# Rescheduling of the attention-output round trip through DRAM: the store and load order on the sync queue, the combine steps, and the tail across two blocks

A Trainium2 kernel in raw Bass, reviewed for correctness before it was run.

## The reference

~~~python
import numpy as np
import jax
import jax.numpy as jnp
def _softmax(x, axis=-1):
    return jax.nn.softmax(x, axis=axis)
def _gelu(x):
    return jax.nn.gelu(x, approximate=True)
def _silu(x):
    return jax.nn.silu(x)
def _sigmoid(x):
    return jax.nn.sigmoid(x)
def _layernorm(x, axis=-1, eps=1e-05):
    m = jnp.mean(x, axis=axis, keepdims=True)
    v = jnp.var(x, axis=axis, keepdims=True)
    return (x - m) / jnp.sqrt(v + eps)
def _scatter_add(tgt, idx, src, axis=0):
    return tgt.at[idx].add(src)
def _segment_sum(src, seg, n):
    return jax.ops.segment_sum(src, seg, n)
kernel_name = 'mk_perceiver_d1_seqx_r4_711486'
def setup_inputs(seed: int=0):
    np.random.seed(seed)
    _w = jnp.asarray
    def _rec_inputs():
        import jax
        import jax.numpy as jnp
        _rk = jax.random.key(seed)
        x = -7.109e-05 + 0.9999 * jax.random.normal(jax.random.fold_in(_rk, 1), (1, 256, 1024), jnp.float32)
        _lenS = 256 - jax.random.randint(jax.random.fold_in(_rk, 7), (1,), 0, max(1, 256 // 4) + 1, jnp.int32)
        _lenS2 = 4096 - jax.random.randint(jax.random.fold_in(_rk, 8), (1,), 0, max(1, 4096 // 4) + 1, jnp.int32)
        _ctx_4096P = jax.random.normal(jax.random.fold_in(_rk, 11), (1, 16, 1024), jnp.float32)
        _ctx_4096c = jax.random.dirichlet(jax.random.fold_in(_rk, 511), 0.3 * jnp.ones((16,), jnp.float32), (1, 4096))
        _ctx_4096t = jnp.einsum('bsk,bkd->bsd', _ctx_4096c, _ctx_4096P)
        _ctx_4096t = _ctx_4096t * jax.lax.rsqrt(jnp.mean(jnp.square(_ctx_4096t)) + 1e-12) * 0.953939
        ctx_4096 = -2.6191e-05 + 0.999952 * (_ctx_4096t + 0.3 * jax.random.normal(jax.random.fold_in(_rk, 611), (1, 4096, 1024), jnp.float32))
        return (x, ctx_4096)
    x, ctx_4096 = _rec_inputs()
    def _L0_xattn_setup():
        import jax, jax.numpy as jnp
        import numpy as np
        TEXT_DIM = 1024
        FEATURE_DIM = 1024
        def _xavier_uniform(key, shape):
            fan_in, fan_out = (shape[1], shape[0])
            limit = float(np.sqrt(6.0 / (fan_in + fan_out)))
            return jax.random.uniform(key, shape, jnp.float32, -limit, limit)
        key = jax.random.key(seed)
        k1, k2, k3, k4 = jax.random.split(key, 4)
        text = jax.random.normal(k1, (8, 512, TEXT_DIM), jnp.float32)
        features = jax.random.normal(k2, (8, 144, FEATURE_DIM), jnp.float32)
        Wq = _xavier_uniform(k3, (FEATURE_DIM, TEXT_DIM))
        bq = jnp.zeros((FEATURE_DIM,), jnp.float32)
        Wk = _xavier_uniform(k4, (FEATURE_DIM, FEATURE_DIM))
        bk = jnp.zeros((FEATURE_DIM,), jnp.float32)
        return {'text': text, 'features': features, 'Wq': Wq, 'bq': bq, 'Wk': Wk, 'bk': bk}
    _L0_xattn_all = _L0_xattn_setup()
    _L0_xattn_in = {k: v for k, v in _L0_xattn_all.items() if k in ('Wq', 'bq', 'Wk', 'bk')}
    del _L0_xattn_all
    def _L0_attn_setup():
        import jax, jax.numpy as jnp
        import numpy as np
        D_MODEL, N_HEADS, LATENT, ROPE = (1024, 128, 128, 64)
        HEAD_DIM = D_MODEL // N_HEADS
        B, S = (2, 256)
        key = jax.random.key(seed)
        ks = jax.random.split(key, 9)
        def w(k, i, o):
            return jax.random.normal(k, (i, o), dtype=jnp.float32) * (1.0 / np.sqrt(i))
        return {'x': jax.random.normal(ks[0], (B, S, D_MODEL), dtype=jnp.float32), 'Wq_down': w(ks[1], D_MODEL, LATENT), 'Wq_up': w(ks[2], LATENT, N_HEADS * HEAD_DIM), 'Wq_rope': w(ks[3], D_MODEL, N_HEADS * ROPE), 'Wkv_down': w(ks[4], D_MODEL, LATENT), 'Wk_up': w(ks[5], LATENT, N_HEADS * HEAD_DIM), 'Wv_up': w(ks[6], LATENT, N_HEADS * HEAD_DIM), 'Wk_rope': w(ks[7], D_MODEL, ROPE), 'Wo': w(ks[8], N_HEADS * HEAD_DIM, D_MODEL)}
    _L0_attn_all = _L0_attn_setup()
    _L0_attn_in = {k: v for k, v in _L0_attn_all.items() if k in ('Wq_down', 'Wq_up', 'Wq_rope', 'Wkv_down', 'Wk_up', 'Wv_up', 'Wk_rope', 'Wo')}
    del _L0_attn_all
    def _L0_ffn_setup():
        import jax, jax.numpy as jnp
        import numpy as np
        THRESHOLD = 3.0
        def _ste_quant_rows(a):
            scale = jnp.max(jnp.abs(a), axis=-1, keepdims=True) / 127.0
            scale = jnp.maximum(scale, 1e-08)
            q = jnp.clip(jnp.round(a / scale), -127.0, 127.0) * scale
            return a + jax.lax.stop_gradient(q - a)
        def _linear8bit(x, W, b):
            col_max = jnp.max(jnp.abs(x), axis=tuple(range(x.ndim - 1)))
            outlier = col_max > THRESHOLD
            x_in = jnp.where(outlier, 0.0, x)
            x_out = jnp.where(outlier, x, 0.0)
            y = _ste_quant_rows(x_in) @ _ste_quant_rows(W).T
            y = y + x_out @ W.T + b
            return y
        key = jax.random.key(seed)
        k1, k2, k3, k4, k5 = jax.random.split(key, 5)
        dim1, dim2 = (1024, 4096)
        x = jax.random.normal(k1, (4, 512, dim1), dtype=jnp.float32)
        W1 = jax.random.normal(k2, (dim2, dim1), dtype=jnp.float32) * 0.02
        b1 = jax.random.normal(k3, (dim2,), dtype=jnp.float32) * 0.01
        W2 = jax.random.normal(k4, (dim1, dim2), dtype=jnp.float32) * 0.02
        b2 = jax.random.normal(k5, (dim1,), dtype=jnp.float32) * 0.01
        return {'x': x, 'W1': W1, 'b1': b1, 'W2': W2, 'b2': b2}
    _L0_ffn_all = _L0_ffn_setup()
    _L0_ffn_in = {k: v for k, v in _L0_ffn_all.items() if k in ('W1', 'b1', 'W2', 'b2')}
    del _L0_ffn_all
    return {'x': x, 'ctx_4096': ctx_4096, 'L0_xattn_Wq': _L0_xattn_in['Wq'], 'L0_xattn_bq': _L0_xattn_in['bq'], 'L0_xattn_Wk': _L0_xattn_in['Wk'], 'L0_xattn_bk': _L0_xattn_in['bk'], 'L0_attn_Wq_down': _L0_attn_in['Wq_down'], 'L0_attn_Wq_up': _L0_attn_in['Wq_up'], 'L0_attn_Wq_rope': _L0_attn_in['Wq_rope'], 'L0_attn_Wkv_down': _L0_attn_in['Wkv_down'], 'L0_attn_Wk_up': _L0_attn_in['Wk_up'], 'L0_attn_Wv_up': _L0_attn_in['Wv_up'], 'L0_attn_Wk_rope': _L0_attn_in['Wk_rope'], 'L0_attn_Wo': _L0_attn_in['Wo'], 'L0_ffn_W1': _L0_ffn_in['W1'], 'L0_ffn_b1': _L0_ffn_in['b1'], 'L0_ffn_W2': _L0_ffn_in['W2'], 'L0_ffn_b2': _L0_ffn_in['b2']}
def reference(x, ctx_4096, L0_xattn_Wq, L0_xattn_bq, L0_xattn_Wk, L0_xattn_bk, L0_attn_Wq_down, L0_attn_Wq_up, L0_attn_Wq_rope, L0_attn_Wkv_down, L0_attn_Wk_up, L0_attn_Wv_up, L0_attn_Wk_rope, L0_attn_Wo, L0_ffn_W1, L0_ffn_b1, L0_ffn_W2, L0_ffn_b2):
    import jax
    import jax.numpy as jnp
    def _L0_xattn_ref(text, features, Wq, bq, Wk, bk):
        import jax, jax.numpy as jnp
        import numpy as np
        TEXT_DIM = 1024
        FEATURE_DIM = 1024
        def _xavier_uniform(key, shape):
            fan_in, fan_out = (shape[1], shape[0])
            limit = float(np.sqrt(6.0 / (fan_in + fan_out)))
            return jax.random.uniform(key, shape, jnp.float32, -limit, limit)
        Q = jnp.einsum('btx,dx->btd', text, Wq) + bq
        K = jnp.einsum('bpx,dx->bpd', features, Wk) + bk
        scale = 1.0 / jnp.sqrt(jnp.asarray(K.shape[-1], K.dtype))
        scores = jnp.einsum('btd,bpd->btp', Q, K) * scale
        attn = jax.nn.softmax(scores, axis=-1)
        attended = jnp.einsum('btp,bpd->btd', attn, features)
        return attended
    def _L0_attn_ref(x, Wq_down, Wq_up, Wq_rope, Wkv_down, Wk_up, Wv_up, Wk_rope, Wo):
        import jax, jax.numpy as jnp
        import numpy as np
        D_MODEL, N_HEADS, LATENT, ROPE = (1024, 128, 128, 64)
        HEAD_DIM = D_MODEL // N_HEADS
        B, S = (2, 256)
        b, s, _ = x.shape
        c_q = x @ Wq_down
        c_kv = x @ Wkv_down
        q_c = (c_q @ Wq_up).reshape(b, s, N_HEADS, HEAD_DIM)
        q_r = (x @ Wq_rope).reshape(b, s, N_HEADS, ROPE)
        k_c = (c_kv @ Wk_up).reshape(b, s, N_HEADS, HEAD_DIM)
        v_c = (c_kv @ Wv_up).reshape(b, s, N_HEADS, HEAD_DIM)
        k_r = x @ Wk_rope
        scale = jnp.asarray((HEAD_DIM + ROPE) ** 0.5, x.dtype)
        scores = (jnp.einsum('bqhd,bkhd->bhqk', q_c, k_c) + jnp.einsum('bqhd,bkd->bhqk', q_r, k_r)) / scale
        attn = jax.nn.softmax(scores, axis=-1)
        out = jnp.einsum('bhqk,bkhd->bqhd', attn, v_c)
        out = out.reshape(b, s, N_HEADS * HEAD_DIM)
        return out @ Wo
    def _L0_ffn_ref(x, W1, b1, W2, b2):
        import jax, jax.numpy as jnp
        import numpy as np
        THRESHOLD = 3.0
        def _ste_quant_rows(a):
            scale = jnp.max(jnp.abs(a), axis=-1, keepdims=True) / 127.0
            scale = jnp.maximum(scale, 1e-08)
            q = jnp.clip(jnp.round(a / scale), -127.0, 127.0) * scale
            return a + jax.lax.stop_gradient(q - a)
        def _linear8bit(x, W, b):
            col_max = jnp.max(jnp.abs(x), axis=tuple(range(x.ndim - 1)))
            outlier = col_max > THRESHOLD
            x_in = jnp.where(outlier, 0.0, x)
            x_out = jnp.where(outlier, x, 0.0)
            y = _ste_quant_rows(x_in) @ _ste_quant_rows(W).T
            y = y + x_out @ W.T + b
            return y
        h = _linear8bit(x, W1, b1)
        return _linear8bit(h, W2, b2)
    x = x + _L0_xattn_ref(_layernorm(x, axis=-1), ctx_4096, L0_xattn_Wq, L0_xattn_bq, L0_xattn_Wk, L0_xattn_bk)
    x = x + _L0_attn_ref(_layernorm(x, axis=-1), L0_attn_Wq_down, L0_attn_Wq_up, L0_attn_Wq_rope, L0_attn_Wkv_down, L0_attn_Wk_up, L0_attn_Wv_up, L0_attn_Wk_rope, L0_attn_Wo)
    x = x + _L0_ffn_ref(_layernorm(x, axis=-1), L0_ffn_W1, L0_ffn_b1, L0_ffn_W2, L0_ffn_b2)
    return x
_drawn_inputs = setup_inputs
def setup_inputs(seed=0):
    import zlib
    import numpy as np
    out = dict(_drawn_inputs(seed))
    spreads = {'L0_xattn_bq': (0.0, 0.311), 'L0_xattn_bk': (0.0, 0.8)}
    factors = {'L0_ffn_b1': 5.951, 'L0_ffn_b2': 8.0}
    for name, (base, spread) in spreads.items():
        noise = np.random.default_rng([zlib.crc32(name.encode()), seed]).standard_normal(out[name].shape)
        drawn = base * np.exp(spread * noise) if base else spread * noise
        out[name] = jnp.asarray(drawn.astype(out[name].dtype))
    for name, factor in factors.items():
        out[name] = (out[name] * factor).astype(out[name].dtype)
    return out
~~~

## The kernel before

This version passed the check below.

Parts that the change does not touch are left out, as marked.

~~~python
import math
from contextlib import ExitStack
import concourse.bass as bass
from concourse import mybir
ALU = mybir.AluOpType
ACT = mybir.ActivationFunctionType
AX = mybir.AxisListType
F32 = mybir.dt.float32
F32R = mybir.dt.float32r
BF16 = mybir.dt.bfloat16
F16 = mybir.dt.float16
RMAX = bass.bass_isa.ReduceOp.max
ds = bass.ds
P = 128
HALF = 512
CH = 4
EPS = 1e-5
MAGIC = 12582912.0
QMAX = 127.0
TINY_SCALE = 1e-8
THRESHOLD = 3.0
ROPE, HEAD, NHEADS, LATENT = 64, 8, 128, 128
GROUP = 4
SLOTS = 3
# ... lines 25 to 38 left out
def build(nc, x, ctx_in, Wq, bq, Wk, bk, Wqd, Wqu, Wqr, Wkvd, Wku, Wvu, Wkr, Wo, W1, b1, W2, b2, out):
    _, T, D = x.shape
    _, S, _ = ctx_in.shape
    F = W1.shape[0]
    QT, KT = T // P, D // P
    NCTX = S // HALF
    NF = F // P
    NG = NHEADS // GROUP
    GC = GROUP * ROPE
    assert T == 256 and D == 1024 and QT == 2 and KT == 8 and NCTX == 8 and NF == 32 and NG == 32
    assert Wqr.shape == (D, NHEADS * ROPE) and LATENT == P
    x_t = x.rearrange("a (t p) d -> p (a t) d", p=P)
    out_t = out.rearrange("a (t p) d -> p (a t) d", p=P)
# ... lines 52 to 61 left out
    with top:
        def sb(scope, name, shape, dt=F32):
            return scope.enter_context(nc.sbuf_tensor(name, shape, dt))
        def sem(name):
            return top.enter_context(nc.semaphore(name))
        bank = [top.enter_context(nc.psum_tensor(f"bank{i}", [P, HALF], F32)) for i in range(8)]
# ... lines 68 to 97 left out
        USE_WQ, USE_WK, USE_SCORES, USE_ATTEND, USE_ROPE = 0, 1, 2, 6, 10
        USE_WO = USE_ROPE + NG // 2
# ... lines 100 to 103 left out
        LN_LINKS = 8
# ... lines 105 to 126 left out
        def transpose_rows(pe, nat, n, ready, base=0, free=None):
            for t in range(QT):
                pe.wait_ge(ln_y, n * QT + t + 1)
                for k in range(KT):
                    if free is not None and t == 0 and k == KT // 2:
                        free()
                    c = (k % 2) * T + t * P
                    last = pe.transpose(bank[base + k // 2][:, c:c + P], nat[:, t, k * P:(k + 1) * P], ident[:, :])
                    if t == QT - 1 and k % 2:
                        last.then_inc(ready, 1)
        xs = ExitStack()
        with xs:
# ... lines 139 to 156 left out
            YT = KT // 2
            panel_ready, panel_max = [sem("panel_ready0"), sem("panel_ready1")], sem("panel_max")
            IN_Q, IN_SCORES, IN_ATTEND = 8, 3, 2
            BEFORE_ATTEND = IN_Q + IN_SCORES * NCTX
# ... lines 161 to 374 left out
            SBANKS = 4
# ... lines 376 to 497 left out
            with at:
# ... lines 499 to 507 left out
                with nc.Block() as block:
# ... lines 509 to 531 left out
                    def _(pe):
# ... lines 533 to 545 left out
                        def step(c, b, ahead, end=False):
# ... lines 547 to 553 left out
                            for t, q in order:
                                if q == 0 and t < 2:
                                    pe.wait_ge(n_dve, c * 2 + (t + 1))
                                elif q == 0:
                                    pe.wait_ge(n_pool, c * 2 + (t - 1))
                                for h in range(2):
                                    last = product(pe, bank[4 + 2 * q + h][:, :],
                                                   (pt_h[b][:, t, q * P:(q + 1) * P], pt_l[b][:, t, q * P:(q + 1) * P]),
                                                   (nat_h(b)[:, t, h * HALF:(h + 1) * HALF],
                                                    nat_l(b)[:, t, h * HALF:(h + 1) * HALF]),
                                                   False, end and t == CH - 1)
                                if end and q == 0 and t == CH - 1:
                                    last.then_inc(pv_done, 1)
                            last.then_inc(pv_done, 1)
# ... lines 568 to 656 left out
        with ml:
            QBUF = 3
            VW = 32
# ... lines 660 to 673 left out
            HT = P // HEAD
            opv_dram = nc.dram_tensor("opv", [NG, P, T], F32, kind="Internal").ap()
            content_dram = [nc.dram_tensor(f"content_{n}", [KT, SLOTS * P, T], F32, kind="Internal").ap() for n in "qk"]
# ... lines 677 to 689 left out
            wh, wl = ([sb(ml, f"w{p}0", [P, KT, GC], F32R)] for p in "hl")
            def half_of(tile, half):
                return tile[:, 4 * half:4 * half + 4, :]
            def high_w(act, g):
                landed(act, g % 2, USE_ROPE + g // 2)
# ... lines 695 to 703 left out
            SHIFT = 10.0 * math.log(2.0)
            filled, cleared, perm = sem("filled"), sem("cleared"), sem("perm")
            with ExitStack() as pr, nc.Block() as block:
# ... lines 707 to 739 left out
                def _(pe):
# ... lines 741 to 751 left out
                    for u in range(KT // 2):
                        for i, c in enumerate((cq, ckv)):
                            n = 2 * u + i
                            pe.wait_ge(perm, i + 1)
                            if n >= 4:
                                pe.wait_ge(con_lo, n - 3)
                            elif n == 2:
                                pe.wait_ge(kr_lo, 2)
                            for t in range(2):
# ... lines 761 to 837 left out
            val_mid, val_ready, pv_ready = sem("val_mid"), sem("val_ready"), sem("pv_ready")
            o_staged, o_stored, o_norm = sem("o_staged"), sem("o_stored"), sem("o_norm")
            o_loaded, o_sum = [sem("o_loaded0"), sem("o_loaded1")], sem("o_sum")
            w1_ready, w1_max = sem("w1_ready"), sem("w1_max")
            RSQRT = float(HEAD + ROPE) ** -0.5
            def part(tile, i):
                return pv_parts[tile % 2][:, i, :]
            def stage_outputs(dve, g):
                dve.wait_ge(pv_ready, g + 1)
                if g >= 2:
                    dve.wait_ge(o_stored, (g - 1) * 16)
                dve.tensor_copy(stage[g % 2][:, :], bank[7][:, 0:T]).then_inc(o_staged, 1)
            def store_outputs(sp, g):
                sp.wait_ge(o_staged, g + 1)
                sp.dma_start(opv_dram[g], stage[g % 2][:, :]).then_inc(o_stored, 16)
            def load_outputs(sp, g):
                tile = g // 4
                if g % 4 == 0 and tile >= 2:
                    sp.wait_ge(o_norm, tile - 1)
                sp.wait_ge(o_stored, (g + 1) * 16)
                for h in range(GROUP):
                    r = (g % 4) * GROUP * HEAD + h * HEAD
                    sp.dma_start(pv_parts[tile % 2][r:r + HEAD, :, :],
                                 opv_dram[g][h * VW:(h + 1) * VW].rearrange("(t d) q -> d t q", d=HEAD)).then_inc(o_loaded[tile % 2], 16)
            def combine(dve, tile, op):
                o = oT[:, tile, :]
                if op == 0:
                    dve.wait_ge(o_loaded[tile % 2], (tile // 2 + 1) * 4 * GROUP * 16)
                    dve.tensor_tensor(o, part(tile, 0), part(tile, 1), ALU.add).then_inc(o_sum, 1)
                elif op == 1:
                    dve.wait_ge(o_sum, tile * 3 + 1)
                    dve.tensor_tensor(o, o, part(tile, 2), ALU.add).then_inc(o_sum, 1)
                elif op == 2:
                    dve.reciprocal(rsum[:, :], part(tile, 3)).then_inc(o_sum, 1)
                else:
                    dve.wait_ge(o_sum, tile * 3 + 3)
                    dve.tensor_tensor(o, o, rsum[:, :], ALU.mult).then_inc(o_norm, 1)
            def ot_high(act, kk):
                act.activation(act_h[1][:, 2 * kk:2 * kk + 2, :], oT[:, 2 * kk:2 * kk + 2, :], ACT.Copy).then_inc(ot_hi, 1)
# ... lines 877 to 880 left out
            FIRST = -2
            def valid(g):
                return 0 <= g < NG
            with ExitStack() as hd, nc.Block() as block:
                for buffers, p in ((wh, "h"), (wl, "l")):
                    buffers.append(sb(hd, f"w{p}1", [P, KT, GC], F32R))
                qrope = [sb(hd, f"qrope{i}", [P, GROUP, T], F32R) for i in range(QBUF)]
                w1p = sb(hd, "w1p", [P, D])
                LATE = IN_Q + NCTX
                ph, pl = ([sb(hd, f"p{n}{i}", [P, GROUP, QT, T], F16) for i in range(2)] for n in "hl")
                pv_parts = [sb(hd, "pv_parts", [P, 4, T]), rows_q]
                @block.sync
                def _(sp):
                    def content(g):
                        b = g % QBUF
                        if g % 8 == 0:
                            sp.wait_ge(stored[g // 8], 2 * SLOTS * 16)
                        if g >= QBUF:
                            sp.wait_ge(st_ready, (g - QBUF + 1) * GROUP)
                        own = slice(b * GROUP, (b + 1) * GROUP)
                        columns = slice((g % 4) * GROUP * T, (g % 4 + 1) * GROUP * T)
                        for dst, i in ((qmix[b], 0), (kmix[:, own, :], 1)):
                            src = content_dram[i][g // 4].rearrange("(r h) q -> r (h q)", h=HT)
                            sp.dma_start(f32(dst[ROPE:ROPE + SLOTS * HEAD, :, :]).rearrange("p h q -> p (h q)"),
                                         src[:, columns]).then_inc(mix_ready[b], 16)
                    def duplicate(g, pair):
                        b = g % QBUF
                        sp.wait_ge(q_hi, g * GROUP + 2 * pair + 2)
                        for s in range(2):
                            h = 2 * pair + s
                            sp.dma_start(f32(qmix[b][0:ROPE, h, :]),
                                         f32(qrope[b][s * ROPE:(s + 1) * ROPE, h, :])).then_inc(dup_ready[b][pair], 16)
                    def next_w(g):
                        sp.wait_ge(w_lo, (g - 1) * 2)
                        load(sp, g % 2, rope_raw(g % 2), rope_t[:, :, g * GC:(g + 1) * GC])
                    def next_w1(n):
                        if n > LATE:
                            sp.wait_ge(w1_max, n - LATE)
                        sp.dma_start(w1p[:, :], w1_n[n]).then_inc(w1_ready, 16)
                    next_w(2)
                    for g in range(FIRST, NG + 1):
                        if valid(g + 2):
                            content(g + 2)
                        if valid(g - 2):
                            load_outputs(sp, g - 2)
                        if valid(g + 2):
                            duplicate(g + 2, 0)
                        if 0 <= g + 2 < 6:
                            store_content(sp, 1 + (g + 2) // 2, (g + 2) % 2)
                        if valid(g + 2):
                            duplicate(g + 2, 1)
                        if valid(g) and g % 2 == 0:
                            next_w1(LATE + g // 2)
                        if valid(g + 5):
                            next_w(g + 5)
                        elif g + 5 < NG + 2:
                            b = (g + 5) % 2
                            sp.wait_ge(w_lo, (g + 4) * 2)
                            load(sp, b, raw(b), wo_t[:, CH * b:CH * b + CH, :])
                        if valid(g - 1):
                            store_outputs(sp, g - 1)
                @block.tensor
                def _(pe):
                    def rope_q(g, pair, k0):
                        if not valid(g):
                            return
                        b = g % 2
                        if k0 % 4 == 0:
                            pe.wait_ge(w_lo, g * 2 + k0 // 4 + 1)
                        if k0 == 0 and g:
                            pe.wait_ge(q_lo, (g - 1) * GROUP + 2 * (pair + 1))
                        for k in (k0, k0 + 1):
                            last = product(pe, bank[pair][:, 0:T],
                                           (wh[b][:, k, pair * P:(pair + 1) * P], wl[b][:, k, pair * P:(pair + 1) * P]),
                                           (act_h[0][:, k, :], act_l[0][:, k, :]), k == 0, k == KT - 1)
                        if k == KT - 1:
                            last.then_inc(q_ready, 1)
                    def scores_q(g, h):
                        if not valid(g):
                            return
                        b, n = g % QBUF, g * GROUP + h
                        if h == 0:
                            pe.wait_ge(mix_ready[b], (g // QBUF + 1) * 2 * 16)
                        if h % 2 == 0:
                            pe.wait_ge(dup_ready[b][h // 2], (g // QBUF + 1) * 2 * 16)
                        if n >= 2:
                            pe.wait_ge(nm_ready, n - 1)
                        for t in range(QT):
                            last = pe.matmul(bank[3 + h % 2][:, t * T:(t + 1) * T], qmix[b][0:96, h, t * P:(t + 1) * P],
                                             kmix[0:96, b * GROUP + h, :], start=True, stop=True)
                        last.then_inc(mx_ready, 1)
                    def turn_max(g):
                        if not valid(g):
                            return
                        pe.wait_ge(nm_ready, (g + 1) * GROUP)
                        if g:
                            pe.wait_ge(m_row, g)
                        for t in range(QT):
                            last = pe.transpose(bank[2][0:GROUP, t * P:(t + 1) * P], nmax[g % 2][:, t, :], ident[:, :])
                        last.then_inc(nt_ready, 1)
                    def scores_k(g, h):
                        if not valid(g):
                            return
                        b, n = g % QBUF, g * GROUP + h
# ... lines 985 to 996 left out
                    def attend(g):
                        if not valid(g):
                            return
                        if g == 0:
# ... lines 1001 to 1010 left out
                        last.then_inc(pv_ready, 1)
                    for g in range(FIRST, NG + 1):
                        rope_q(g + 2, 0, 0)
                        rope_q(g + 2, 0, 2)
# ... lines 1015 to 1031 left out
                def _(act):
                    def next_w(g):
                        if valid(g):
                            if g >= 2:
                                act.wait_ge(q_ready, (g - 1) * 2)
                            high_w(act, g)
                    def high_q(g, pair):
                        if not valid(g):
                            return
                        act.wait_ge(q_ready, g * 2 + pair + 1)
                        for s in range(2):
                            r = slice(s * ROPE, (s + 1) * ROPE)
                            act.activation(qrope[g % QBUF][r, 2 * pair + s, :], bank[pair][r, 0:T], ACT.Copy).then_inc(q_hi, 1)
                    def max_rows(g):
                        if not valid(g):
                            return
                        act.wait_ge(nt_ready, g + 1)
                        act.activation(qmix[g % QBUF][96:100, :, :],
                                       bank[2][0:GROUP, 0:T].unsqueeze(1).to_broadcast([GROUP, GROUP, T]), ACT.Copy).then_inc(m_row, 1)
                    def exps(g, h):
                        if not valid(g):
                            return
                        n = g * GROUP + h
                        act.wait_ge(st_ready, n + 1)
                        act.activation(bank[5 + h % 2][:, :], bank[5 + h % 2][:, :], ACT.Exp, scale=RSQRT,
                                       bias=exp_shift[:, 0:1]).then_inc(ex_ready, 1)
                    def high_p(g, h):
                        if not valid(g):
                            return
                        n = g * GROUP + h
                        act.wait_ge(ex_ready, n + 1)
                        if g >= 2:
                            act.wait_ge(pv_ready, g - 1)
                        act.activation(ph[g % 2][:, h, :, :].rearrange("p k q -> p (k q)"), bank[5 + h % 2][:, :], ACT.Copy).then_inc(p_hi, 1)
                    for g in range(FIRST, NG):
                        next_w(g + 3)
                        exps(g, 0)
                        high_p(g, 0)
                        exps(g, 1)
                        high_q(g + 2, 0)
                        high_p(g, 1)
                        high_q(g + 2, 1)
                        exps(g, 2)
                        high_p(g, 2)
                        exps(g, 3)
                        high_p(g, 3)
                        max_rows(g + 1)
                        if g == NG - 2:
                            for kk in range(KT // 2 - 2):
                                act.wait_ge(o_norm, 2 * kk + 2)
                                ot_high(act, kk)
                    act.wait_ge(o_norm, NG // 4 - 1)
                    ot_high(act, KT // 2 - 2)
                @block.vector
                def _(dve):
                    def maxima(g, h):
                        if valid(g):
                            dve.wait_ge(mx_ready, g * GROUP + h + 1)
                            dve.tensor_reduce(nmax[g % 2][:, :, h:h + 1], bank[3 + h % 2][:, :].rearrange("p (t k) -> p t k", t=QT),
                                              axis=AX.X, op=ALU.max, negate=True).then_inc(nm_ready, 1)
                    def low_q(g, pair):
                        if not valid(g):
                            return
                        dve.wait_ge(q_hi, g * GROUP + 2 * (pair + 1))
                        for s in range(2):
                            h = 2 * pair + s
                            own, other = slice(s * ROPE, (s + 1) * ROPE), slice((1 - s) * ROPE, (2 - s) * ROPE)
                            dve.tensor_tensor(qrope[g % QBUF][other, h, :], bank[pair][own, 0:T], f32(qrope[g % QBUF][own, h, :]),
                                              ALU.subtract).then_inc(q_lo, 1)
                    def low_p(g, h):
                        if valid(g):
                            dve.wait_ge(p_hi, g * GROUP + h + 1)
                            dve.tensor_tensor(pl[g % 2][:, h, :, :].rearrange("p k q -> p (k q)"), bank[5 + h % 2][:, :],
                                              ph[g % 2][:, h, :, :].rearrange("p k q -> p (k q)"), ALU.subtract).then_inc(p_lo, 1)
                    def maximum_w1(n):
                        dve.wait_ge(w1_ready, (n - LATE) * 16 + 16)
                        dve.tensor_reduce(am1[:, n:n + 1], w1p[:, :], axis=AX.X, op=ALU.max,
                                          apply_absolute_value=True).then_inc(w1_max, 1)
                    def combine_next(g):
                        tile, op = (g - 6) // 4, (g - 6) % 4
                        if g >= 6 and tile < NG // 4 - 2:
                            combine(dve, tile, op)
                        elif g == NG - 2 or g == NG - 1:
                            for op in ((0, 1), (2, 3))[g - NG + 2]:
                                combine(dve, NG // 4 - 2, op)
                    for g in range(FIRST, NG):
                        maxima(g + 1, 0)
                        combine_next(g)
                        maxima(g + 1, 1)
                        low_p(g, 0)
                        maxima(g + 1, 2)
                        maxima(g + 1, 3)
                        low_p(g, 1)
                        low_q(g + 2, 0)
                        low_q(g + 2, 1)
                        low_p(g, 2)
                        if valid(g - 1):
                            stage_outputs(dve, g - 1)
                        low_p(g, 3)
                        if valid(g) and g % 2 == 1:
                            maximum_w1(LATE + g // 2)
                        if g == NG - 2:
                            for kk in range(KT // 2 - 2):
                                ot_low(dve, kk)
                    stage_outputs(dve, NG - 1)
                    ot_low(dve, KT // 2 - 2)
                @block.gpsimd
                def _(pool):
                    def values():
                        for kt in range(QT):
                            for h in range(2):
                                r = by_head(vrest[:, kt, h * HALF:(h + 1) * HALF])
                                pool.tensor_copy(value_part(kt, h, 1), r).then_inc(val_mid, 1)
                                pool.wait_ge(val_mid, 2 * kt + h + 1)
                                pool.tensor_tensor(value_part(kt, h, 2), r, value_part(kt, h, 1), ALU.subtract).then_inc(val_ready, 1)
                    for g in range(FIRST, NG):
                        if valid(g + 3):
                            if g + 3 >= 2:
                                pool.wait_ge(q_ready, (g + 2) * 2)
                            split_w(pool, g + 3)
                        if g == FIRST + 1:
                            values()
        ff = ExitStack()
        with ff:
            hT = sb(ff, "hT", [P, NF, T])
            yT, absy = hT[:, 0:KT, :], hT[:, KT:2 * KT, :]
            runmax, absh = sb(ff, "runmax", [P, T]), sb(ff, "absh", [P, 2, CH, T])
            rnd = [sb(ff, f"rnd{i}", [P, HALF]) for i in range(4)]
            W_all = sb(ff, "W_all", [P, 4, KT, HALF], F32R)
            W_h, W_l = ([W_all[:, 2 * b + i, :, :] for b in range(2)] for i in range(2))
            WO_h, WO_l = ([w.rearrange("p k n -> p (k n)").rearrange("p (j d) -> p j d", j=CH) for w in ws] for ws in (W_h, W_l))
            wo_hi, wo_dve, wo_pool = sem("wo_hi"), sem("wo_dve"), sem("wo_pool")
            x2_ready, x2_done = sem("x2_ready"), sem("x2_done")
            y3_ready, y3_out, q1_chain, ab1, rm1, q1_b, q1_hi, q1_lo = (
                sem(n) for n in ("y3_ready", "y3_out", "q1_chain", "ab1", "rm1", "q1_b", "q1_hi", "q1_lo"))
            q1_scaled, par, y_inl, y_max = (sem(n) for n in ("q1_scaled", "par", "y_inl", "y_max"))
            t_ready, hb_ready, b_ready, b_hi, b_lo = (sem(n) for n in ("t_ready", "hb_ready", "b_ready", "b_hi", "b_lo"))
            hp_ready, h_scaled, hm, ab_ready, r_max = (sem(n) for n in ("hp_ready", "h_scaled", "hm", "ab_ready", "r_max"))
            NW1 = NF // CH
            EARLY = 3
            W_AFTER = [[k for k in (EARLY + 2 * p, EARLY + 2 * p + 1) if k < KT] for p in range(KT // 2)]
            TILES_AT = ((), (0,), (), (1,), (), (2,), (), (3,))
            TILES_AT_FIRST = ((), (), (), (), (0, 1), (2,), (3,), ())
            TILES_AT_LAST = ((), (0,), (), (), (1,), (), (), (2, 3))
            MAXIMA_AT_LAST = ((), (0,), (1, 2), (3,))
            SCALE_AT = ((), (), (0,), (1,), (2,), (3,), (), ())
            SCALE_AT_FIRST = ((), (0,), (1,), (2, 3), (), (), (), ())
            DVE_ROWS = 3
            with nc.Block() as block:
                @block.sync
                def _(sp):
                    load_outputs(sp, NG - 1)
                    for c in range(2):
                        sp.wait_ge(wo_dve, DVE_ROWS * (c + 1))
                        sp.wait_ge(wo_pool, (CH - DVE_ROWS) * (c + 1))
                        load(sp, c, raw(c), w1_t[c])
                    with sp.Fori(0, NW1 // 2 - 1) as i:
                        for b in range(2):
                            sp.wait_ge(hb_ready, i * (2 * KT) + KT * (b + 1))
                            load(sp, b, raw(b), w1_t[ds(i * 2 + (b + 2), 1)].rearrange("a p j n -> p (a j) n"))
                    for b in range(2):
                        sp.wait_ge(hb_ready, KT * (NW1 - 1 + b))
                        load(sp, b, raw(b), w2_t[:, CH * b:CH * b + CH, 0:D])
                @block.tensor
                def _(pe):
                    pe.sem_inc(hp_ready, CH)
                    pe.wait_ge(o_staged, NG)
                    def wo_product(k, q, h):
                        c, j = k // CH, k % CH
                        pe.wait_ge(ot_lo, k // 2 + 1)
                        if j < DVE_ROWS:
                            pe.wait_ge(wo_dve, DVE_ROWS * c + j + 1)
                        else:
                            pe.wait_ge(wo_pool, (CH - DVE_ROWS) * c + j - DVE_ROWS + 1)
                        return product(pe, bank[4 + 2 * q + h][:, :],
                                       (act_h[1][:, k, q * P:(q + 1) * P], act_l[1][:, k, q * P:(q + 1) * P]),
                                       (WO_h[c][:, j, h * HALF:(h + 1) * HALF], WO_l[c][:, j, h * HALF:(h + 1) * HALF]),
                                       k == 0, k == KT - 1)
                    def turn(c1, b, k):
                        pe.wait_ge(b_ready, c1 * KT + (k + 1))
                        for j in range(CH):
                            last = pe.transpose(bank[k % 4][:, j * P:(j + 1) * P], raw(b)[:, j, k * P:(k + 1) * P], ident[:, :])
                        last.then_inc(hb_ready, 1)
                    TURN_AT = (0, 1, 3, 4, 6, 7, 9, 10)
                    def first_step():
                        for k in range(KT):
                            pe.wait_ge(b_lo, 4 + k + 1)
                            pe.wait_ge(q1_lo, k + 1)
                            for j in range(CH):
                                last = product(pe, bank[4 + j][:, 0:T],
                                               (W_h[0][:, k, j * P:(j + 1) * P], W_l[0][:, k, j * P:(j + 1) * P]),
                                               (act_h[0][:, k, :], act_l[0][:, k, :]), k == 0, k == KT - 1)
                                if k == KT - 1:
                                    last.then_inc(hp_ready, 1)
                            if k == 0:
                                turn(0, 0, KT - 1)
                            elif k >= 2:
                                if k == 2:
                                    pe.wait_ge(t_ready, 2 * CH)
# ... lines 1231 to 1271 left out
                def _(act):
# ... lines 1273 to 1279 left out
                    def biased(c, b, j):
                        act.wait_ge(h_scaled, c * CH + (CH + j + 1))
                        n = c * CH + j
                        tile = hT[:, ds(n, 1), :].rearrange("p a q -> p (a q)")
                        act.activation(absh[:, b, j, :], tile, ACT.Abs, bias=b1c[:, ds(n, 1)]).then_inc(ab_ready, 1)
                        act.activation(tile, tile, ACT.Identity, bias=b1c[:, ds(n, 1)])
                    def step(c, b, n2, inverse, first=False, tiles=TILES_AT):
                        act.wait_ge(hp_ready, c * CH + CH)
                        for k in range(KT):
# ... lines 1289 to 1291 left out
                            for j in tiles[k]:
                                if j == 0 and not first:
                                    act.wait_ge(r_max, c * CH - (CH - 1))
                                biased(c, b, j)
                    for c in range(2):
                        for j in range(CH):
                            if j == 0:
                                landed(act, c, USE_WO)
                            act.activation(WO_h[c][:, j, :], raw(c)[:, j, :], ACT.Copy).then_inc(wo_hi, 1)
                    act.wait_ge(o_norm, NG // 4)
                    ot_high(act, KT // 2 - 1)
                    act.wait_ge(q1_chain, 2)
# ... lines 1304 to 1362 left out
                def _(dve):
# ... lines 1364 to 1382 left out
                    def step(c, b, prev, mag, tiles=TILES_AT, end=False):
                        for k in range(KT):
                            rounded(c + 1, k, mag)
                            if prev is not None and k == 0:
                                columns(prev, 1 - b, 0, CH, prev * 3)
                            if prev is not None and k == 1:
                                dve.wait_ge(hm, prev * 3 + 2)
                            if prev is not None and k in (1, 2, 3, 4):
                                rows(prev, 1 - b, k - 1)
                            for j in tiles[k]:
# ... lines 1393 to 1401 left out
                    for c in range(2):
                        for j in range(CH):
                            if c == 1 and j == 2:
                                for op in range(4):
                                    combine(dve, NG // 4 - 1, op)
                            if c == 1 and j == 3:
                                ot_low(dve, KT // 2 - 1)
                            if j < DVE_ROWS:
# ... lines 1410 to 1491 left out
            NQ = F // D
# ... lines 1493 to 1496 left out
            LAG = 4
            SCALE2_AT = ((0, 1), (2, 3), (), (), (), (), (), ())
            with nc.Block() as block:
# ... lines 1500 to 1503 left out
                NCH = 2 * NQ
# ... lines 1505 to 1515 left out
                def _(pe):
# ... lines 1517 to 1525 left out
                    def step(c, b, nq, ahead, first=False):
                        for k in range(KT):
                            if k < KT - LAG:
                                if not first:
                                    turn(c, b, k + LAG)
                            elif ahead:
                                if k == KT - LAG:
                                    pe.wait_ge(t2_ready, c * CH + 2 * CH)
# ... lines 1534 to 1537 left out
                            for j in range(CH):
                                r = CH * b + j
                                last = product(pe, bank[4 + r // 2][:, (r % 2) * T:(r % 2 + 1) * T],
                                               (V_h[:, k, j * P:(j + 1) * P], V_l[:, k, j * P:(j + 1) * P]),
                                               (hq_h[:, ds(n, 1), :].rearrange("p a q -> p (a q)"),
                                                hq_l[:, ds(n, 1), :].rearrange("p a q -> p (a q)")), False, not ahead and k == KT - 1)
                            last.then_inc(j_done, 1)
                            if not ahead and k == KT - 2:
                                rows_back(0)
                    def rows_back(h):
# ... lines 1548 to 1562 left out
                def _(act):
# ... lines 1564 to 1581 left out
                    def step(c, b, n1, nq, more, first=False):
                        for k in range(KT):
                            for j in SCALE2_AT[k] if n1 is not None and not first else ():
                                scale_rows(c + 1, 1 - b, n1, j)
                            if k < KT - LAG:
                                if not first:
                                    high(c, k + LAG)
                            elif n1 is not None:
                                high(c + 1, k + LAG - KT)
                            if more:
# ... lines 1592 to 1612 left out
                def _(dve):
# ... lines 1614 to 1617 left out
                    link(dve.reciprocal(rsx[:, :], sx2[:, :]))
                    def tile(x, n):
                        return x[:, ds(n, 1), :].rearrange("p a q -> p (a q)")
                    def scaled(n):
                        dve.tensor_tensor(tile(hT, n), tile(hT, n), rsx[:, :], ALU.mult).then_inc(q2_chain, 1)
                    def codes(n):
                        m = mag2[:, ds(n, 1)]
                        dve.wait_ge(q2_chain, n + 3)
                        dve.tensor_scalar(tile(hT, n), tile(hT, n), m, m, ALU.add, ALU.subtract).then_inc(q2_b, 1)
                    def low_h(n):
                        dve.wait_ge(q2_hi, n + 1)
                        dve.tensor_tensor(tile(hq_l, n), tile(hT, n), f32(tile(hq_h, n)), ALU.subtract).then_inc(q2_lo, 1)
                    def rounded(c1, k, nq):
                        dve.wait_ge(j_ready, c1 * KT + (k + 1))
# ... lines 1632 to 1641 left out
                    def step(c, b, nq, ahead, more, first=False):
                        for k in range(KT):
                            if k < KT - LAG:
                                if not first:
                                    rounded(c, k + LAG, nq)
                            elif ahead:
                                rounded(c + 1, k + LAG - KT, nq + b)
                            if more and b == 0:
                                scaled(nq * KT + (KT + k))
                                codes(nq * KT + (KT + k))
                            elif more:
                                low_h(nq * KT + (KT + k))
                    step(0, 0, 0, True, True, first=True)
# ... lines 1655 to 1672 left out
_INS = ["x", "ctx_4096", "L0_xattn_Wq", "L0_xattn_bq", "L0_xattn_Wk", "L0_xattn_bk", "L0_attn_Wq_down", "L0_attn_Wq_up",
        "L0_attn_Wq_rope", "L0_attn_Wkv_down", "L0_attn_Wk_up", "L0_attn_Wv_up", "L0_attn_Wk_rope", "L0_attn_Wo",
        "L0_ffn_W1", "L0_ffn_b1", "L0_ffn_W2", "L0_ffn_b2"]
_OUT = ((1, 256, 1024), "float32")
def kernel(**inputs):
# ... lines 1678 to 1683 left out
    for name in _INS:
        a = _np.ascontiguousarray(inputs[name])
        arrays[f"in_{name}_dram"] = a
        args.append(nc.dram_tensor(f"in_{name}_dram", a.shape, _mybir.dt.from_np(a.dtype), kind="ExternalInput").ap())
    shape, dtype = _OUT
    args.append(nc.dram_tensor("out_dram", shape, _mybir.dt.from_np(_np.dtype(dtype)), kind="ExternalOutput").ap())
# ... lines 1690 to 1693 left out
~~~

## The change

The per-group attention outputs are staged from PSUM, stored to DRAM, and loaded back in a transposed layout for the combine. The change loads a group two trips later than before, so that the sync engine no longer stalls on the round trip of a store it has only just issued. The combine steps move two trips later to match. Tile 6 is combined after the loop, and loads 29 and 30 move into the following block, where load 31 already was.

~~~diff
--- before.py
+++ after.py
@@ -918,12 +918,14 @@
                             sp.wait_ge(w1_max, n - LATE)
                         sp.dma_start(w1p[:, :], w1_n[n]).then_inc(w1_ready, 16)
                     next_w(2)
                     for g in range(FIRST, NG + 1):
+                        if valid(g - 2):
+                            store_outputs(sp, g - 2)
                         if valid(g + 2):
                             content(g + 2)
-                        if valid(g - 2):
-                            load_outputs(sp, g - 2)
+                        if valid(g - 4):
+                            load_outputs(sp, g - 4)
                         if valid(g + 2):
                             duplicate(g + 2, 0)
                         if 0 <= g + 2 < 6:
                             store_content(sp, 1 + (g + 2) // 2, (g + 2) % 2)
@@ -936,10 +938,9 @@
                         elif g + 5 < NG + 2:
                             b = (g + 5) % 2
                             sp.wait_ge(w_lo, (g + 4) * 2)
                             load(sp, b, raw(b), wo_t[:, CH * b:CH * b + CH, :])
-                        if valid(g - 1):
-                            store_outputs(sp, g - 1)
+                    store_outputs(sp, NG - 1)
                 @block.tensor
                 def _(pe):
                     def rope_q(g, pair, k0):
                         if not valid(g):
@@ -1079,9 +1080,9 @@
                         if g == NG - 2:
                             for kk in range(KT // 2 - 2):
                                 act.wait_ge(o_norm, 2 * kk + 2)
                                 ot_high(act, kk)
-                    act.wait_ge(o_norm, NG // 4 - 1)
+                    act.wait_ge(o_norm, NG // 4 - 2)
                     ot_high(act, KT // 2 - 2)
                 @block.vector
                 def _(dve):
                     def maxima(g, h):
@@ -1107,14 +1108,10 @@
                         dve.wait_ge(w1_ready, (n - LATE) * 16 + 16)
                         dve.tensor_reduce(am1[:, n:n + 1], w1p[:, :], axis=AX.X, op=ALU.max,
                                           apply_absolute_value=True).then_inc(w1_max, 1)
                     def combine_next(g):
-                        tile, op = (g - 6) // 4, (g - 6) % 4
-                        if g >= 6 and tile < NG // 4 - 2:
-                            combine(dve, tile, op)
-                        elif g == NG - 2 or g == NG - 1:
-                            for op in ((0, 1), (2, 3))[g - NG + 2]:
-                                combine(dve, NG // 4 - 2, op)
+                        if g >= 8:
+                            combine(dve, (g - 8) // 4, (g - 8) % 4)
                     for g in range(FIRST, NG):
                         maxima(g + 1, 0)
                         combine_next(g)
                         maxima(g + 1, 1)
@@ -1133,8 +1130,10 @@
                         if g == NG - 2:
                             for kk in range(KT // 2 - 2):
                                 ot_low(dve, kk)
                     stage_outputs(dve, NG - 1)
+                    for op in range(4):
+                        combine(dve, NG // 4 - 2, op)
                     ot_low(dve, KT // 2 - 2)
                 @block.gpsimd
                 def _(pool):
                     def values():
@@ -1179,9 +1178,10 @@
             DVE_ROWS = 3
             with nc.Block() as block:
                 @block.sync
                 def _(sp):
-                    load_outputs(sp, NG - 1)
+                    for g in range(NG - 3, NG):
+                        load_outputs(sp, g)
                     for c in range(2):
                         sp.wait_ge(wo_dve, DVE_ROWS * (c + 1))
                         sp.wait_ge(wo_pool, (CH - DVE_ROWS) * (c + 1))
                         load(sp, c, raw(c), w1_t[c])
~~~

## The check

The check is the build for the chip, then a run in the instruction-level simulator with its race detector on. The run must end, and the outputs must be finite and agree with the reference within bounds. The ways it can end:

A. it passes
B. a data race: two accesses to the same memory (SBUF, PSUM or DRAM) that nothing orders, a PSUM bank conflict among them
C. a semaphore race: a wait that different increments can meet, or an increment or clear that is not ordered with a wait and can change what the wait sees
D. deadlock or hang: instructions wait on each other for ever, whether the build finds the cycle, the simulator stops, or the run times out
E. NaN or inf turns up in an output or on the way
F. wrong values: finite, but they differ from the reference by more than the check allows
G. a read of memory that was never written or still holds another tile's data, or an access out of bounds
H. the build refuses the kernel: no space, an operand or instruction that the hardware rules do not allow, or a check of the builder such as low-precision accumulation
I. the chip stops the program with an error

## The review, before the run

**Coverage.** Stores: trips -2..32 call `store_outputs(sp, g - 2)` for groups 0..30, and `store_outputs(sp, NG - 1)` adds 31. This is the old issue order, since the end of trip g is the start of trip g+1. Loads: `load_outputs(sp, g - 4)` covers 0..28 and the next block covers 29..31. Combines: `g >= 8` gives tiles 0..5 over g = 8..31, tile 6 follows the loop, and tile 7 stays in the next block. Nothing is lost or doubled.

**Buffers across the block edge.** `pv_parts[0]` belongs to scope `hd`. The loads moved out of the block are all tile 7, which uses `rows_q`, already used there before. Tile 6 uses `pv_parts[0]` and is combined before the vector engine leaves the block. Safe.

**`o_loaded`, `o_norm`, `o_sum`.** Each tile makes 16 loads of 16, and op 0 waits for (tile // 2 + 1) * 256, the full count. Tile t+2 starts loading at trip 4t+12 behind `o_norm >= t+1`, which the vector engine gives at trip 4t+11. The margin is unchanged and there is no cycle. At the end, load 28 waits for `o_norm >= 6`, given at g = 31 before `stage_outputs(30)`. Safe.

**`act.wait_ge(o_norm, NG // 4 - 2)`.** `ot_high(2)` reads tiles 4 and 5, and a count of 6 means tiles 0..5 are done. Tile 6, written meanwhile, is a different slice. Safe.

**`o_stored`.** One semaphore counts every store, 16 per DMA, and has two waiters. `load_outputs(g)` waits for `(g + 1) * 16`. `stage_outputs(g)` waits for `(g - 1) * 16` before it overwrites `stage[g % 2]`.

Before the change, load(g-2) came straight after store(g-2) and waited for every store issued so far. Store g-1 was therefore issued only after stores 0..g-2 had landed. At most one store was in flight, so each threshold had one meaning.

That wait is now gone from between the stores. At the start:
- Trip 2 issues store 0. Trip 3 issues store 1, gated only by `o_staged >= 2`. Staging group 1 waits on no store (`if g >= 2`), so stores 0 and 1 can be in flight together.
- `stage_outputs(2)` then waits for `o_stored >= 16`. Unless something else shows store 0 complete first, sixteen increments may come from store 0, from store 1, or from a mixture. The wait is meant to show that store 0 has finished reading `stage[0]`.
- Trip 4 issues store 2 and then load(0), which also waits for 16, with stores 1 and 2 behind it.

In steady state, load(g-4) waits for (g-3)*16 while stores g-3 and g-2 may be outstanding. Loads 29 and 30 in the next block wait for 480 and 496 beside stores 30 and 31.

Sharing the sync queue does not help. The Trainium skill's "DMA: Bandwidth & Descriptors" says completion is not FIFO per issuing engine, and that two DMAs in flight on one semaphore can satisfy a wait meant for the earlier one. The consequences would be a load of `opv_dram[g]` before its store lands, or a `stage` buffer overwritten while still being read.

The rest of the kernel avoids this pattern. `mix_ready[b]`, `dup_ready[b][pair]` and `o_loaded[tile % 2]` have one semaphore per slot, and `w1_ready` is paced by `w1_max`. `o_stored` could use two or more semaphores indexed by group, with reuse gated.

**Numerics, shapes and PSUM.** The arithmetic and access patterns are unchanged. Bank 7 is still read only in `stage_outputs`, and the next block's PE still waits for `o_staged >= NG`.

The least trustworthy place is the shared `o_stored` count. Ordinary timing probably still gives the right numbers, so the race detector is the likelier reporter, and the ambiguous wait comes before any DRAM or SBUF conflict that follows from it.

Chances: A 11%, B 7%, C 76%, D 2%, E 1%, F 1%, G 1%, H 1%, I 0%.

Forecast: C.

## The result

The version failed with a semaphore race.

~~~text
SemaphoreRace: DVE (I-9303) waits for semaphore $196 o_stored >= 464, which can be met by SP (I-3777) (incremented it to 464) and also by SP (I-3786) (incremented it to 480): on hardware the wait may pass after either.
~~~

## The repair

A later version passed the same check. Against the failing version:

~~~diff
--- before.py
+++ after.py
@@ -830,37 +830,38 @@
                                               value_part(kt, h, 0), ALU.subtract).then_inc(v_lo, 1)
             ot_hi, ot_lo = sem("ot_hi"), sem("ot_lo")
             rsum = sx2
             q_ready, q_hi, q_lo = sem("q_ready"), sem("q_hi"), sem("q_lo")
             mix_ready = [sem(f"mix_ready{b}") for b in range(QBUF)]
             dup_ready = [[sem(f"dup_ready{b}_{p}") for p in range(2)] for b in range(QBUF)]
             mx_ready, nm_ready, nt_ready, m_row = sem("mx_ready"), sem("nm_ready"), sem("nt_ready"), sem("m_row")
             st_ready, ex_ready, p_hi, p_lo = sem("st_ready"), sem("ex_ready"), sem("p_hi"), sem("p_lo")
             val_mid, val_ready, pv_ready = sem("val_mid"), sem("val_ready"), sem("pv_ready")
-            o_staged, o_stored, o_norm = sem("o_staged"), sem("o_stored"), sem("o_norm")
+            o_staged, o_norm = sem("o_staged"), sem("o_norm")
+            o_stored = [sem("o_stored0"), sem("o_stored1")]
             o_loaded, o_sum = [sem("o_loaded0"), sem("o_loaded1")], sem("o_sum")
             w1_ready, w1_max = sem("w1_ready"), sem("w1_max")
             RSQRT = float(HEAD + ROPE) ** -0.5
             def part(tile, i):
                 return pv_parts[tile % 2][:, i, :]
             def stage_outputs(dve, g):
                 dve.wait_ge(pv_ready, g + 1)
                 if g >= 2:
-                    dve.wait_ge(o_stored, (g - 1) * 16)
+                    dve.wait_ge(o_stored[g % 2], g // 2 * 16)
                 dve.tensor_copy(stage[g % 2][:, :], bank[7][:, 0:T]).then_inc(o_staged, 1)
             def store_outputs(sp, g):
                 sp.wait_ge(o_staged, g + 1)
-                sp.dma_start(opv_dram[g], stage[g % 2][:, :]).then_inc(o_stored, 16)
+                sp.dma_start(opv_dram[g], stage[g % 2][:, :]).then_inc(o_stored[g % 2], 16)
             def load_outputs(sp, g):
                 tile = g // 4
                 if g % 4 == 0 and tile >= 2:
                     sp.wait_ge(o_norm, tile - 1)
-                sp.wait_ge(o_stored, (g + 1) * 16)
+                sp.wait_ge(o_stored[g % 2], (g // 2 + 1) * 16)
                 for h in range(GROUP):
                     r = (g % 4) * GROUP * HEAD + h * HEAD
                     sp.dma_start(pv_parts[tile % 2][r:r + HEAD, :, :],
                                  opv_dram[g][h * VW:(h + 1) * VW].rearrange("(t d) q -> d t q", d=HEAD)).then_inc(o_loaded[tile % 2], 16)
             def combine(dve, tile, op):
                 o = oT[:, tile, :]
                 if op == 0:
                     dve.wait_ge(o_loaded[tile % 2], (tile // 2 + 1) * 4 * GROUP * 16)
                     dve.tensor_tensor(o, part(tile, 0), part(tile, 1), ALU.add).then_inc(o_sum, 1)
~~~

## Why

**The fault.** All stores add 16 to the one semaphore `o_stored`, through `sp.dma_start(opv_dram[g], stage[g % 2][:, :]).then_inc(o_stored, 16)`. The waits on it are absolute counts of stores.

The message names the vector engine, and its only wait on `o_stored` in the lines shown is `dve.wait_ge(o_stored, (g - 1) * 16)` in `stage_outputs`. A threshold of 464 is 29 × 16, so g = 30. That call comes in trip 31 of the vector loop, through `stage_outputs(dve, g - 1)`. It is about to overwrite `stage[0]`, so it needs store 28, the 29th store, to have finished.

The increments to 464 and 480 are the 29th and 30th stores, numbers 28 and 29. On the sync engine `store_outputs(sp, g - 2)` issues store 28 in trip 30 and store 29 in trip 31.

Between them, trip 30 has only `load_outputs(26)` (one wait and four DMAs) and `next_w1` (one wait and one DMA). Then come the `o_staged` wait and store 29. That makes nine steps from one store to the next, which fits I-3777 and I-3786 if each wait and each DMA is one instruction.

None of those waits needs store 28:
- `load_outputs(26)` waits for 27 × 16 = 432, so for store 26.
- Store 29 waits for `o_staged` >= 30, which comes from `stage_outputs(29)`. That call itself waited for 448, so for store 27.

Stores 28 and 29 can therefore be in flight together from a count of 448. Increments of either can be among the sixteen that bring it to 464.

**Why the earlier version passed.** There each trip from 2 on ran `load_outputs(sp, g - 2)`, which waits for (g - 1) × 16, before `store_outputs(sp, g - 1)`. Stores 0..g-2 had all landed before store g-1 was issued, so each threshold had one possible source. The load's wait was also what kept the stores one at a time. Delaying the load by two trips removed that.

**The repair.** It gives each stage slot its own semaphore, `o_stored = [sem("o_stored0"), sem("o_stored1")]`, and rewrites the three uses.
- `stage_outputs(30)` waits for `o_stored[0]` >= 15 × 16 = 240, which is stores 0, 2, ..., 28.
- The next increment of that semaphore is store 30. It waits for `o_staged` >= 31, which the copy in `stage_outputs(30)` raises after its own wait. So only store 28 can meet the wait.
- The loads are covered too. Store g+2 may be issued before load g, but it follows `stage_outputs(g + 2)`, which already waited for store g on the same semaphore.

This is a cure: at most one store per semaphore is outstanding, and each wait means the store it names. The delayed loads stay as they were, and the repaired version passed. All three rewritten uses and the declaration are needed; `o_staged` and `o_norm` are declared as before. The rescheduled combines and the scalar engine's lower `o_norm` threshold were left alone and are not part of the fault.

**Not settled.** By the code, `stage_outputs(2)` with stores 0 and 1 looks like the same case, yet the message names group 30. One difference is visible: up to group 29 the vector engine has first waited, through `maxima`, on scores that need `content` loads issued behind the store in question, and trip 30 issues no such load. The evidence does not show how the checker picks the wait it reports, nor whether the simulated values were wrong.

## On a chip

Yes, harm is possible: sixteen increments made up partly of store 29's could let the vector engine overwrite `stage[0]` while store 28 still reads it, so wrong attention outputs would be stored with no error. This rests on the code and on the Trainium skill's "DMA: Bandwidth & Descriptors", which says two DMAs in flight on one semaphore can satisfy the earlier one's wait and reports stale data from this on trn2. No chip run is shown.

## The review in hindsight

The forecast and cause were right. The deciding step was asking what the moved load had been ordering: "That wait is now gone from between the stores." It then took `stage_outputs` as a waiter with two possible suppliers, which is the pair the tool reports, at group 30 instead of the review's example at group 2.

One detail is loose. The review says "Trip 4 issues store 2 and then load(0), which also waits for 16, with stores 1 and 2 behind it", as if store 2 could help meet that wait. Store 2 waits for `o_staged` >= 3, which `stage_outputs(2)` raises only after its own wait for 16 has passed. So the count is already 16 when the sync engine reaches load 0, and that wait adds no ambiguity of its own. The same holds for load 29 behind store 31. Load 30 is different: no `stage_outputs` call waits for 496, so its wait beside store 31 is ambiguous in its own right.

## What to carry to other kernels

When a wait is moved later to hide a round trip, check what else it held apart: here a load's wait also kept two stores from being in flight on one semaphore. For every absolute threshold on a DMA semaphore, list the DMAs whose increments may land before the wait passes; if together they can carry the count beyond the threshold, and the later ones were not issued behind a wait for the earlier ones, reaching it does not say which has landed. Give each slot its own semaphore, and check that the next DMA on it is issued only after the wait for the previous one.
